# Filter-mixing pipeline of the second stage: where GpSimd waits for ScalarE's PSUM evacuations

A Trainium2 kernel in raw Bass, reviewed for correctness before it was run.

## The reference

~~~python
import numpy as np
import jax
import jax.numpy as jnp
def _softmax(x, axis=-1):
    return jax.nn.softmax(x, axis=axis)
def _gelu(x):
    return jax.nn.gelu(x, approximate=True)
def _silu(x):
    return jax.nn.silu(x)
def _sigmoid(x):
    return jax.nn.sigmoid(x)
def _layernorm(x, axis=-1, eps=1e-05):
    m = jnp.mean(x, axis=axis, keepdims=True)
    v = jnp.var(x, axis=axis, keepdims=True)
    return (x - m) / jnp.sqrt(v + eps)
def _scatter_add(tgt, idx, src, axis=0):
    return tgt.at[idx].add(src)
def _segment_sum(src, seg, n):
    return jax.ops.segment_sum(src, seg, n)
kernel_name = 'mk_seq_postln_d1_jaxref_r4_667b9b'
def setup_inputs(seed: int=0):
    np.random.seed(seed)
    _w = jnp.asarray
    def _L0_attn_setup():
        import jax, jax.numpy as jnp
        import numpy as np
        from jax.scipy.linalg import solve_triangular
        B, L, D, H = (1, 512, 256, 4)
        DK = DV = D // H
        CONV = 4
        FIR_S, FIR_M, FIR_L = (3, 15, 63)
        CHUNK = 32
        def _l2norm(x):
            return x * jax.lax.rsqrt(jnp.sum(x * x, -1, keepdims=True) + 1e-06)
        def _short_conv(x, w):
            K = w.shape[-1]
            l = x.shape[1]
            xp = jnp.pad(x, ((0, 0), (K - 1, 0), (0, 0)))
            y = sum((xp[:, j:j + l, :] * w[:, j] for j in range(K)))
            return jax.nn.silu(y)
        def _fir(x, filt):
            b, l, h, d = x.shape
            K = filt.shape[-1]
            xf = jnp.transpose(x.reshape(b, l, h * d), (0, 2, 1))
            y = jax.lax.conv_general_dilated(xf, filt.reshape(h * d, 1, K), (1,), [(K - 1, 0)], feature_group_count=h * d)
            return jnp.transpose(y, (0, 2, 1)).reshape(b, l, h, d)
        def _delta_rule_chunkwise(q, k, v, beta):
            b, h, Lq, dk = q.shape
            c = CHUNK
            n = Lq // c
            q = _l2norm(q)
            k = _l2norm(k)
            v = v * beta[..., None]
            kb = k * beta[..., None]
            rs = lambda t: t.reshape(b, h, n, c, t.shape[-1])
            qc, kc, vc, kbc = (rs(q), rs(k), rs(v), rs(kb))
            tri_strict = jnp.tril(jnp.ones((c, c), bool), -1)
            A = jnp.where(tri_strict, -(kbc @ jnp.swapaxes(kc, -1, -2)), 0.0)
            eye = jnp.eye(c, dtype=q.dtype)
            M = eye - A
            T = solve_triangular(M, jnp.broadcast_to(eye, M.shape), lower=True)
            u = T @ vc
            w = T @ kbc
            causal = jnp.tril(jnp.ones((c, c), bool))
            def step(S, inp):
                q_i, k_i, u_i, w_i = inp
                attn = jnp.where(causal, q_i @ jnp.swapaxes(k_i, -1, -2), 0.0)
                u_adj = u_i - w_i @ S
                o_i = q_i @ S + attn @ u_adj
                return (S + jnp.swapaxes(k_i, -1, -2) @ u_adj, o_i)
            S0 = jnp.zeros((b, h, dk, v.shape[-1]), q.dtype)
            mv = lambda t: jnp.moveaxis(t, 2, 0)
            _, o = jax.lax.scan(step, S0, (mv(qc), mv(kc), mv(u), mv(w)))
            return jnp.moveaxis(o, 0, 2).reshape(b, h, Lq, -1)
        def _rmsnorm(x, w, eps=1e-05):
            return x * jax.lax.rsqrt(jnp.mean(x * x, -1, keepdims=True) + eps) * w
        key = jax.random.key(seed)
        ks = jax.random.split(key, 16)
        wn = lambda k, shape, s: jax.random.normal(k, shape, jnp.float32) * s
        def fir_init(k, K):
            f = jnp.zeros((H, DV, K), jnp.float32).at[..., -1].set(1.0)
            return f + wn(k, (H, DV, K), 0.01)
        return {'hidden_states': jax.random.normal(ks[0], (B, L, D), jnp.float32), 'Wq': wn(ks[1], (D, D), 0.02), 'Wk': wn(ks[2], (D, D), 0.02), 'Wv': wn(ks[3], (D, D), 0.02), 'Wb': wn(ks[4], (H, D), 0.02), 'conv_q': wn(ks[5], (D, CONV), 0.1), 'conv_k': wn(ks[6], (D, CONV), 0.1), 'conv_v': wn(ks[7], (D, CONV), 0.1), 'fir_s': fir_init(ks[8], FIR_S), 'fir_m': fir_init(ks[9], FIR_M), 'fir_l': fir_init(ks[10], FIR_L), 'gate_w': wn(ks[11], (H, 5, D), 1.0 / np.sqrt(D)), 'gate_b': jnp.zeros((H, 5), jnp.float32), 'log_temp': jnp.zeros((H, 1), jnp.float32), 'eps_param': jnp.full((H, 1), 0.02, jnp.float32), 'norm_w': jnp.ones((DV,), jnp.float32), 'Wo': wn(ks[12], (D, D), 0.02)}
    _L0_attn_in = _L0_attn_setup()
    def _L0_ffn_setup():
        import jax, jax.numpy as jnp
        import numpy as np
        D_IN, D_HID = (256, 1024)
        def _ternary(key, shape):
            return jax.random.randint(key, shape, -1, 2).astype(jnp.float32)
        def _tlin(x, w, s):
            return jnp.einsum('bsi,oi->bso', x, w) * s
        key = jax.random.key(seed)
        ks = jax.random.split(key, 12)
        inv = lambda fan: 1.0 / np.sqrt(fan).astype(np.float32)
        return {'x': jax.random.normal(ks[0], (4, 512, D_IN), dtype=jnp.float32), 'w1_w': _ternary(ks[1], (D_HID, D_IN)), 'w1_s': jax.random.uniform(ks[2], (D_HID,), dtype=jnp.float32) * inv(D_IN), 'w2_w': _ternary(ks[3], (D_HID, D_IN)), 'w2_s': jax.random.uniform(ks[4], (D_HID,), dtype=jnp.float32) * inv(D_IN), 'h1_w': _ternary(ks[5], (D_HID, D_HID)), 'h1_s': jax.random.uniform(ks[6], (D_HID,), dtype=jnp.float32) * inv(D_HID), 'h2_w': _ternary(ks[7], (D_HID, D_HID)), 'h2_s': jax.random.uniform(ks[8], (D_HID,), dtype=jnp.float32) * inv(D_HID), 'w3_w': _ternary(ks[9], (D_IN, D_HID)), 'w3_s': jax.random.uniform(ks[10], (D_IN,), dtype=jnp.float32) * inv(D_HID)}
    _L0_ffn_in = _L0_ffn_setup()
    _d = {'L0_attn_hidden_states': _L0_attn_in['hidden_states'], 'L0_attn_Wq': _L0_attn_in['Wq'], 'L0_attn_Wk': _L0_attn_in['Wk'], 'L0_attn_Wv': _L0_attn_in['Wv'], 'L0_attn_Wb': _L0_attn_in['Wb'], 'L0_attn_conv_q': _L0_attn_in['conv_q'], 'L0_attn_conv_k': _L0_attn_in['conv_k'], 'L0_attn_conv_v': _L0_attn_in['conv_v'], 'L0_attn_fir_s': _L0_attn_in['fir_s'], 'L0_attn_fir_m': _L0_attn_in['fir_m'], 'L0_attn_fir_l': _L0_attn_in['fir_l'], 'L0_attn_gate_w': _L0_attn_in['gate_w'], 'L0_attn_gate_b': _L0_attn_in['gate_b'], 'L0_attn_log_temp': _L0_attn_in['log_temp'], 'L0_attn_eps_param': _L0_attn_in['eps_param'], 'L0_attn_norm_w': _L0_attn_in['norm_w'], 'L0_attn_Wo': _L0_attn_in['Wo'], 'L0_ffn_w1_w': _L0_ffn_in['w1_w'], 'L0_ffn_w1_s': _L0_ffn_in['w1_s'], 'L0_ffn_w2_w': _L0_ffn_in['w2_w'], 'L0_ffn_w2_s': _L0_ffn_in['w2_s'], 'L0_ffn_h1_w': _L0_ffn_in['h1_w'], 'L0_ffn_h1_s': _L0_ffn_in['h1_s'], 'L0_ffn_h2_w': _L0_ffn_in['h2_w'], 'L0_ffn_h2_s': _L0_ffn_in['h2_s'], 'L0_ffn_w3_w': _L0_ffn_in['w3_w'], 'L0_ffn_w3_s': _L0_ffn_in['w3_s']}
    _x0 = _d['L0_attn_hidden_states']
    _d['L0_attn_hidden_states'] = jax.random.normal(jax.random.fold_in(jax.random.key(seed), 1), (4, 2048, 256), dtype=_x0.dtype)
    del _x0
    return _d
def reference(L0_attn_hidden_states, L0_attn_Wq, L0_attn_Wk, L0_attn_Wv, L0_attn_Wb, L0_attn_conv_q, L0_attn_conv_k, L0_attn_conv_v, L0_attn_fir_s, L0_attn_fir_m, L0_attn_fir_l, L0_attn_gate_w, L0_attn_gate_b, L0_attn_log_temp, L0_attn_eps_param, L0_attn_norm_w, L0_attn_Wo, L0_ffn_w1_w, L0_ffn_w1_s, L0_ffn_w2_w, L0_ffn_w2_s, L0_ffn_h1_w, L0_ffn_h1_s, L0_ffn_h2_w, L0_ffn_h2_s, L0_ffn_w3_w, L0_ffn_w3_s):
    def _L0_attn_ref(hidden_states, Wq, Wk, Wv, Wb, conv_q, conv_k, conv_v, fir_s, fir_m, fir_l, gate_w, gate_b, log_temp, eps_param, norm_w, Wo):
        import jax, jax.numpy as jnp
        import numpy as np
        from jax.scipy.linalg import solve_triangular
        B, L, D, H = (1, 512, 256, 4)
        DK = DV = D // H
        CONV = 4
        FIR_S, FIR_M, FIR_L = (3, 15, 63)
        CHUNK = 32
        def _l2norm(x):
            return x * jax.lax.rsqrt(jnp.sum(x * x, -1, keepdims=True) + 1e-06)
        def _short_conv(x, w):
            K = w.shape[-1]
            l = x.shape[1]
            xp = jnp.pad(x, ((0, 0), (K - 1, 0), (0, 0)))
            y = sum((xp[:, j:j + l, :] * w[:, j] for j in range(K)))
            return jax.nn.silu(y)
        def _fir(x, filt):
            b, l, h, d = x.shape
            K = filt.shape[-1]
            xf = jnp.transpose(x.reshape(b, l, h * d), (0, 2, 1))
            y = jax.lax.conv_general_dilated(xf, filt.reshape(h * d, 1, K), (1,), [(K - 1, 0)], feature_group_count=h * d)
            return jnp.transpose(y, (0, 2, 1)).reshape(b, l, h, d)
        def _delta_rule_chunkwise(q, k, v, beta):
            b, h, Lq, dk = q.shape
            c = CHUNK
            n = Lq // c
            q = _l2norm(q)
            k = _l2norm(k)
            v = v * beta[..., None]
            kb = k * beta[..., None]
            rs = lambda t: t.reshape(b, h, n, c, t.shape[-1])
            qc, kc, vc, kbc = (rs(q), rs(k), rs(v), rs(kb))
            tri_strict = jnp.tril(jnp.ones((c, c), bool), -1)
            A = jnp.where(tri_strict, -(kbc @ jnp.swapaxes(kc, -1, -2)), 0.0)
            eye = jnp.eye(c, dtype=q.dtype)
            M = eye - A
            T = solve_triangular(M, jnp.broadcast_to(eye, M.shape), lower=True)
            u = T @ vc
            w = T @ kbc
            causal = jnp.tril(jnp.ones((c, c), bool))
            def step(S, inp):
                q_i, k_i, u_i, w_i = inp
                attn = jnp.where(causal, q_i @ jnp.swapaxes(k_i, -1, -2), 0.0)
                u_adj = u_i - w_i @ S
                o_i = q_i @ S + attn @ u_adj
                return (S + jnp.swapaxes(k_i, -1, -2) @ u_adj, o_i)
            S0 = jnp.zeros((b, h, dk, v.shape[-1]), q.dtype)
            mv = lambda t: jnp.moveaxis(t, 2, 0)
            _, o = jax.lax.scan(step, S0, (mv(qc), mv(kc), mv(u), mv(w)))
            return jnp.moveaxis(o, 0, 2).reshape(b, h, Lq, -1)
        def _rmsnorm(x, w, eps=1e-05):
            return x * jax.lax.rsqrt(jnp.mean(x * x, -1, keepdims=True) + eps) * w
        b, l, d = hidden_states.shape
        q = _short_conv(hidden_states @ Wq.T, conv_q).reshape(b, l, H, DK)
        k = _short_conv(hidden_states @ Wk.T, conv_k).reshape(b, l, H, DK)
        v_direct = _short_conv(hidden_states @ Wv.T, conv_v).reshape(b, l, H, DV)
        beta = jax.nn.sigmoid(hidden_states @ Wb.T)
        tp = lambda t: jnp.transpose(t, (0, 2, 1, 3))
        delta_out = tp(_delta_rule_chunkwise(tp(q), tp(k), tp(v_direct), jnp.transpose(beta, (0, 2, 1))))
        local_s = _fir(v_direct, fir_s)
        local_m = _fir(v_direct, fir_m)
        local_l = _fir(v_direct, fir_l)
        logits = jnp.einsum('bld,hpd->blhp', hidden_states, gate_w) + gate_b
        temp = jnp.exp(log_temp).reshape(1, 1, H, 1)
        probs = jax.nn.softmax(logits / temp, -1)
        eps = jnp.clip(eps_param, 0.0, 0.2).reshape(1, 1, H, 1)
        probs = probs * (1.0 - 5.0 * eps) + eps
        o = probs[..., 0:1] * local_s + probs[..., 1:2] * local_m + probs[..., 2:3] * local_l + probs[..., 3:4] * delta_out + probs[..., 4:5] * v_direct
        o = _rmsnorm(o, norm_w)
        return o.reshape(b, l, H * DV) @ Wo.T
    def _L0_ffn_ref(x, w1_w, w1_s, w2_w, w2_s, h1_w, h1_s, h2_w, h2_s, w3_w, w3_s):
        import jax, jax.numpy as jnp
        import numpy as np
        D_IN, D_HID = (256, 1024)
        def _ternary(key, shape):
            return jax.random.randint(key, shape, -1, 2).astype(jnp.float32)
        def _tlin(x, w, s):
            return jnp.einsum('bsi,oi->bso', x, w) * s
        h = jax.nn.silu(_tlin(x, w1_w, w1_s)) * _tlin(x, w2_w, w2_s)
        h = jax.nn.gelu(_tlin(h, h1_w, h1_s), approximate=False)
        h = jax.nn.gelu(_tlin(h, h2_w, h2_s), approximate=False)
        return _tlin(h, w3_w, w3_s)
    x = L0_attn_hidden_states
    x = _layernorm(x + _L0_attn_ref(x, L0_attn_Wq, L0_attn_Wk, L0_attn_Wv, L0_attn_Wb, L0_attn_conv_q, L0_attn_conv_k, L0_attn_conv_v, L0_attn_fir_s, L0_attn_fir_m, L0_attn_fir_l, L0_attn_gate_w, L0_attn_gate_b, L0_attn_log_temp, L0_attn_eps_param, L0_attn_norm_w, L0_attn_Wo), axis=-1)
    x = _layernorm(x + _L0_ffn_ref(x, L0_ffn_w1_w, L0_ffn_w1_s, L0_ffn_w2_w, L0_ffn_w2_s, L0_ffn_h1_w, L0_ffn_h1_s, L0_ffn_h2_w, L0_ffn_h2_s, L0_ffn_w3_w, L0_ffn_w3_s), axis=-1)
    return x
_drawn_inputs = setup_inputs
def setup_inputs(seed=0):
    import zlib
    import numpy as np
    out = dict(_drawn_inputs(seed))
    spreads = {'L0_attn_gate_b': (0.0, 0.721),
     'L0_attn_log_temp': (0.0, 0.8),
     'L0_attn_eps_param': (0.019999999552965164, 0.6),
     'L0_attn_norm_w': (1.0, 0.2)}
    factors = {'L0_attn_Wb': 4.478,
     'L0_ffn_w1_w': 8.0,
     'L0_ffn_w1_s': 8.0,
     'L0_ffn_w2_w': 8.0,
     'L0_ffn_w2_s': 8.0,
     'L0_ffn_h1_w': 8.0,
     'L0_ffn_h1_s': 8.0,
     'L0_ffn_h2_w': 8.0,
     'L0_ffn_h2_s': 8.0,
     'L0_ffn_w3_w': 8.0,
     'L0_ffn_w3_s': 8.0}
    for name, (base, spread) in spreads.items():
        noise = np.random.default_rng([zlib.crc32(name.encode()), seed]).standard_normal(out[name].shape)
        drawn = base * np.exp(spread * noise) if base else spread * noise
        out[name] = jnp.asarray(drawn.astype(out[name].dtype))
    for name, factor in factors.items():
        out[name] = (out[name] * factor).astype(out[name].dtype)
    return out
~~~

## The kernel before

This version passed the check below.

Parts that the change does not touch are left out, as marked.

~~~python
import concourse.bass as bass
from concourse import mybir
from contextlib import ExitStack
f32 = mybir.dt.float32
f32r = mybir.dt.float32r
i32 = mybir.dt.int32
ALU = mybir.AluOpType
ACT = mybir.ActivationFunctionType
AX = mybir.AxisListType
P = 128
BATCH, SEQ, D, HEADS = 4, 2048, 256, 4
DK = D // HEADS
KT = D // P
STEPS = SEQ // P
TOK = BATCH * P
CONV = 4
HALO = CONV - 1
XW = P + HALO
FIRS = (3, 15, 63)
NF = len(FIRS)
WIN = 64
FIRPAD = 3 * WIN
FCH = 8
CH = 32
NQ = P // CH
BH = BATCH * KT
NS = 2 * BH
GRP = STEPS * NS
SLOTS = GRP * NQ // P
HID = 1024
HT = HID // P
NGATE = HEADS * 5
NRAW = NGATE + HEADS + HEADS
LN_EPS = 1e-5
L2_EPS = 1e-6
C_ID, C_OFF, C_ATT, C_DIAG, C_ONE, C_SEL, C_END = 0, P, 2 * P, 3 * P, 3 * P + CH, 3 * P + 2 * CH, 3 * P + 2 * CH + 2
W1, W2, H1, H2, W3 = 0, KT * HID, 2 * KT * HID, 2 * KT * HID + HT * HID, 2 * KT * HID + 2 * HT * HID
W_END = W3 + HT * D
class Stage:
    def __init__(self, nc, sems):
        self.nc, self.ctx, self.sems = nc, ExitStack(), sems
    def sb(self, name, shape, dt=f32):
        return self.ctx.enter_context(self.nc.sbuf_tensor(name, shape, dt))
    def ps(self, name, shape):
        return self.ctx.enter_context(self.nc.psum_tensor(name, shape, f32))
    def sem(self, name):
        return self.sems.enter_context(self.nc.semaphore(name))
# ... lines 48 to 56 left out
def project(nc, sems, io, keep):
    st = Stage(nc, sems)
    with st.ctx:
# ... lines 60 to 86 left out
        NL = 4
        CB = 3 * KT
        with nc.Block() as block:
# ... lines 90 to 185 left out
            def _(act):
# ... lines 187 to 220 left out
                for p in range(2):
                    act.sem_inc(k_stored[p], 16)
                step(0, 0, 0, False, True)
                step(1, 1, 0, True, True)
# ... lines 225 to 229 left out
            def _(dve):
                dve.wait_ge(loaded, 16 * NL)
                dve.sem_inc(conv_done, 2)
                dve.sem_inc(small_out, 1)
                dve.sem_inc(vtok_out, 1)
                for p in range(2):
                    dve.sem_inc(v_stored[p], 16)
                def convolution(t, cb):
                    dve.wait_ge(tap_done, t * CB + cb + 1)
# ... lines 239 to 267 left out
            @block.gpsimd
            def _(pool):
                nc.gpsimd.memset(zero[:, :, :], 0.0).then_inc(zeroed, 1)
                def squares(t, p, first):
                    pool.wait_ge(silu_done, t * CB + KT)
                    if not first:
                        pool.wait_ge(small_ready, t)
                    nc.gpsimd.tensor_tensor(sq[:, :, :], yT[p][:, 0:KT, :], yT[p][:, 0:KT, :],
                                            ALU.mult).then_inc(sq_done, 1)
                squares(0, 0, True)
                squares(1, 1, False)
                with pool.Fori(1, STEPS // 2) as i:
                    for p in range(2):
                        squares(i * 2 + p, p, False)
def weights_fir(nc, sems, io, keep):
    st = Stage(nc, sems)
    with st.ctx:
# ... lines 285 to 306 left out
        ident = const[:, C_ID:C_ID + P]
        NT = STEPS * BATCH
        NG = DK // FCH
        lgf = lg[:, :, :, :].rearrange("p t h f -> p (t h) f")
        blocks = gdiag[:, :, :].rearrange("p t (s j) -> p (t s) j", j=CH)
        tri = gdiag[:, :, :].rearrange("p t n -> p (t n)").rearrange("p (s i j) -> p s i j", i=CH, j=CH)
        picked = prod[:, :].rearrange("p (g j) -> p g j", j=CH)
        turned_inv = prod[:, :].rearrange("p (s c i) -> p s c i", c=CH, i=CH)
        FIRST = [WIN + 1 - k for k in FIRS]
        gam_ps = conv[0][:, 0, 0:GRP].rearrange("p (g n) -> p g n", g=GRP // P)
        pw_ps = conv[1][:, 0:2, :].rearrange("p b n -> p (b n)")[:, 0:HEADS * NF * WIN]
        def streams(ap):
            return ap.rearrange("p (t b) (k r) -> p t r (b k)", t=STEPS, r=2)
        prm_in, exps, roots = st.sem("p2_prm_in"), st.sem("p2_exps"), st.sem("p2_roots")
        chain, to_exp, to_root, pw_done = st.sem("p2_chain"), st.sem("p2_to_exp"), st.sem("p2_to_root"), st.sem("p2_pw_done")
        diag_picked, masked, pick_used = st.sem("p2_diag_picked"), st.sem("p2_masked"), st.sem("p2_pick_used")
        diag_scaled, diag_stored, tri_in = st.sem("p2_diag_scaled"), st.sem("p2_diag_stored"), st.sem("p2_tri_in")
        inv_done, inv_stored, turned = st.sem("p2_inv_done"), st.sem("p2_inv_stored"), st.sem("p2_turned")
        tables_turned, tables_out = st.sem("p2_tables_turned"), st.sem("p2_tables_out")
        win_in, toe_in, toe_zero = st.pair("p2_win_in"), st.pair("p2_toe_in"), st.sem("p2_toe_zero")
        conv_ready, conv_out, scaled = st.sem("p2_conv_ready"), st.sem("p2_conv_out"), st.sem("p2_scaled")
        two_done, mixed_done, mixed_stored = st.sem("p2_two_done"), st.sem("p2_mixed_done"), st.sem("p2_mixed_stored")
        with nc.Block() as block:
            @block.sync
            def _(sp):
                src = io["prm"]
                sp.dma_start(prm[:, :], bass.AP(tensor=src.tensor, offset=0, ap=[[0, P], [1, NGATE + 2 * HEADS]])).then_inc(prm_in, 16)
                def windows(h, i):
                    e, b = i // BATCH, i % BATCH
                    src = io["v_s"]
                    sp.dma_start(win[h % 2][:, e * NT + b:e * NT + NT:BATCH, :],
                                 bass.AP(tensor=src.tensor, offset=(b * (SEQ + WIN) + e * WIN) * D + h * DK,
                                         ap=[[D, P], [2 * WIN * D, STEPS], [1, DK]])).then_inc(win_in[h % 2], 16)
                def toeplitz(n):
                    for f, k in enumerate(FIRS):
                        src = io["firp"]
                        sp.dma_start(toe[n % 2][FIRST[f]:, :, f, :],
                                     bass.AP(tensor=src.tensor, offset=(n * FCH * NF + f) * FIRPAD + FIRST[f],
                                             ap=[[1, P - FIRST[f]], [NF * FIRPAD, FCH], [1, WIN]])).then_inc(toe_in[n % 2], 16)
                def store(h):
                    sp.wait_ge(mixed_done, (h + 1) * NG + 2)
                    for e in range(2):
                        for b in range(BATCH):
                            dst = io["mix_s"][b].rearrange("(t e m) d -> e t m d", e=2, m=WIN)[e, :, :, h * DK:h * DK + DK]
                            sp.dma_start(dst, mixed[e * NT + b:e * NT + NT:BATCH, :, :]).then_inc(mixed_stored, 16)
                def blocks_out(name, buf):
                    for g in range(GRP // P):
                        sp.dma_start(io[name][g * P:g * P + P].rearrange("n q i j -> n q (i j)"),
                                     buf[:, g:SLOTS:GRP // P, :, :].rearrange("p q i j -> p q (i j)")).then_inc(inv_stored, 16)
                for i in range(2 * BATCH):
                    windows(0, i)
                sp.wait_ge(toe_zero, 2)
                toeplitz(0)
                toeplitz(1)
                for n in range(HEADS * NG):
                    h, g = n // NG, n % NG
                    sp.wait_ge(conv_ready, n + 1)
                    if n + 2 < HEADS * NG:
                        toeplitz(n + 2)
                    if h + 1 < HEADS:
                        windows(h + 1, g)
                    if g == 0 and h:
                        store(h - 1)
                    if n == HEADS * NG - 4:
                        sp.wait_ge(turned, GRP // P)
                        blocks_out("t_s", turned_inv)
                        sp.wait_ge(inv_done, GRP // P)
                        blocks_out("d_s", tri)
                store(HEADS - 1)
                sp.wait_ge(inv_stored, 16 * 2 * (GRP // P))
                sp.wait_ge(mixed_stored, 16 * 2 * BATCH * HEADS + 16)
            @block.tensor
            def _(pe):
                pe.wait_ge(diag_scaled, 1)
                for g in range(GRP // P):
                    nc.tensor.transpose(gam_ps[:, g, :], gam[:, :, :, :].rearrange("p t r s -> p (t r s)")[:, g * P:g * P + P], ident)
                pe.wait_ge(pw_done, 1)
                for h in range(HEADS):
                    for f in range(NF):
                        for e in range(2):
                            part = slice(e * WIN, e * WIN + WIN)
                            c = (h * NF + f) * WIN
                            last = nc.tensor.matmul(pw_ps[part, c:c + WIN], pw[part, h, f, :], ident[part, part],
                                                    start=True, stop=True)
                last.then_inc(tables_turned, 1)
                pe.wait_ge(tables_out, 2)
                with pe.Fori(0, HEADS // 2) as i:
                    for hp in range(2):
                        pe.wait_ge(win_in[hp], i * (32 * BATCH) + 32 * BATCH)
                        for g in range(NG):
                            n = (i * 2 + hp) * NG + g
                            pe.wait_ge(toe_in[g % 2], (n + (2 - g % 2)) * (8 * NF))
                            pe.wait_ge(conv_out, n + 1)
                            for c in range(FCH):
                                last = nc.tensor.matmul(conv[g % 2][:, c // 2, c % 2 * NF * WIN:(c % 2 + 1) * NF * WIN],
                                                        win[hp][:, :, g * FCH + c], toe[g % 2][:, c, :, :],
                                                        start=True, stop=True)
                            last.then_inc(conv_ready, 1)
            @block.scalar
            def _(act):
                act.wait_ge(prm_in, 16)
                nc.scalar.activation(itemp[:, :], prm[:, NGATE:NGATE + HEADS], ACT.Exp, scale=-1.0).then_inc(exps, 1)
                nc.scalar.activation(beta[:, :, :], raw[:, :, NGATE:NGATE + HEADS], ACT.Exp, scale=-1.0).then_inc(exps, 1)
                act.wait_ge(to_exp, 1)
                nc.scalar.activation(lgf, lgf, ACT.Exp).then_inc(exps, 1)
                act.wait_ge(to_root, 1)
                nc.scalar.activation(scales[:, 0, :, :].rearrange("p t (b h) -> p (t b) h", b=BATCH), ssk[:, :, :], ACT.Sqrt)
                nc.scalar.activation(rq[:, :, :], rq[:, :, :], ACT.Sqrt).then_inc(roots, 1)
                act.wait_ge(diag_scaled, 1)
                act.dma_start(io["a_s"], blocks).then_inc(diag_stored, 16)
                act.wait_ge(tables_turned, 1)
                nc.scalar.activation(gamT[:, :, :], gam_ps, ACT.Copy).then_inc(tables_out, 1)
                nc.scalar.activation(pwT[:, :, :].rearrange("p h (f m) -> p (h f) m", m=WIN)[:, :, ::-1],
                                     pw_ps.rearrange("p (n m) -> p n m", m=WIN), ACT.Copy).then_inc(tables_out, 1)
                act.sem_inc(conv_out, 2)
                act.sem_inc(mixed_done, 2)
                act.wait_ge(diag_stored, 16)
                for q in range(NQ):
                    for g in range(GRP // P):
                        act.dma_start(tri[:, q * (GRP // P) + g, :, :],
                                      io["a_s"][q * CH:q * CH + CH, g * P:g * P + P, :].rearrange("i g j -> g i j")
                                      ).then_inc(tri_in, 16)
                with act.Fori(0, HEADS * NG // 2) as i:
                    for j in range(2):
                        n = i * 2 + j
                        act.wait_ge(conv_ready, n + 1)
                        act.wait_ge(mixed_done, n + 1)
                        nc.scalar.activation(outs[j][:, :, :].rearrange("p (k e) n -> p k e n", e=2),
                                             conv[j][:, :, 0:2 * NF * WIN].rearrange("p k (e n) -> p k e n", e=2),
                                             ACT.Copy).then_inc(conv_out, 1)
            @block.vector
            def _(dve):
                n = [0]
                def link(ins):
                    n[0] += 1
                    ins.then_inc(chain, 1)
                    dve.wait_ge(chain, n[0])
                nc.vector.tensor_scalar(rq[:, :, :], raw[:, :, NGATE + HEADS:NRAW], L2_EPS, None, ALU.add)
                nc.vector.tensor_tensor(picked, blocks, bcast_mid(const[:, C_ONE:C_ONE + CH], GRP), ALU.mult).then_inc(diag_picked, 1)
                dve.wait_ge(prm_in, 16)
                link(nc.vector.tensor_tensor(lg[:, :, :, :].rearrange("p t h f -> p t (h f)"), raw[:, :, 0:NGATE],
                                             bcast_mid(prm[:, 0:NGATE], NT), ALU.add))
                dve.wait_ge(exps, 1)
                link(nc.vector.tensor_tensor(lg[:, :, :, :], lg[:, :, :, :],
                                             bcast(bcast_mid(itemp[:, :], NT), 5), ALU.mult))
                link(nc.vector.tensor_reduce(mx[:, :], lgf, AX.X, ALU.max))
                nc.vector.tensor_tensor(lgf, lgf, bcast(mx[:, :], 5), ALU.subtract).then_inc(to_exp, 1)
                link(nc.vector.tensor_scalar(eps[:, :], prm[:, NGATE + HEADS:NGATE + 2 * HEADS], 0.0, 0.2, ALU.max, ALU.min))
                link(nc.vector.tensor_scalar(slope[:, :], eps[:, :], -5.0, 1.0, ALU.mult, ALU.add))
                dve.wait_ge(exps, 2)
                link(nc.vector.tensor_scalar(beta[:, :, :], beta[:, :, :], 1.0, None, ALU.add))
                link(nc.vector.reciprocal(beta[:, :, :], beta[:, :, :]))
                dve.wait_ge(diag_picked, 1)
                link(nc.vector.tensor_reduce(kk[:, :, :, :].rearrange("p t r s -> p (t r s)"), picked, AX.X, ALU.add))
                for par in range(2):
                    last = nc.vector.tensor_scalar(streams(ssk[:, :, :])[:, :, par, :], kk[:, :, par, :], L2_EPS, None, ALU.add)
                last.then_inc(to_root, 1)
                dve.wait_ge(to_root, 1)
                link(nc.vector.reciprocal(half[:, :, :], ssk[:, :, :]))
                link(nc.vector.tensor_tensor(half[:, :, :], half[:, :, :], beta[:, :, :], ALU.mult))
                for par in range(2):
                    last = nc.vector.tensor_copy(gam[:, :, par, :], streams(half[:, :, :])[:, :, par, :])
                link(last)
                dve.wait_ge(masked, 1)
                nc.vector.tensor_tensor(blocks, blocks, bcast(gam[:, :, :, :].rearrange("p t r s -> p (t r s)"), CH),
                                        ALU.mult).then_inc(diag_scaled, 1)
                dve.wait_ge(exps, 3)
                link(nc.vector.tensor_reduce(mx[:, :], lgf, AX.X, ALU.add))
                link(nc.vector.reciprocal(mx[:, :], mx[:, :]))
                link(nc.vector.tensor_tensor(lgf, lgf, bcast(mx[:, :], 5), ALU.mult))
                link(nc.vector.tensor_tensor(lg[:, :, :, :], lg[:, :, :, :], bcast(bcast_mid(slope[:, :], NT), 5), ALU.mult))
                nc.vector.tensor_tensor(pw[:, :, :, :].rearrange("p h f t -> p t h f"), lg[:, :, :, :],
                                        bcast(bcast_mid(eps[:, :], NT), 5), ALU.add).then_inc(pw_done, 1)
                dve.wait_ge(pw_done, 1)
                dve.wait_ge(roots, 1)
                link(nc.vector.reciprocal(rq[:, :, :], rq[:, :, :]))
                nc.vector.tensor_tensor(scales[:, 1, :, :].rearrange("p t (b h) -> p (t b) h", b=BATCH), rq[:, :, :],
                                        pw[:, :, 3, :].rearrange("p h t -> p t h"), ALU.mult)
                def inverse_row(i):
                    pr = prod[:, 0:SLOTS * i * i].rearrange("p (s c j) -> p s c j", s=SLOTS, c=i)
                    a = tri[:, :, i, 0:i]
                    a = bass.AP(tensor=a.tensor, offset=a.offset, ap=[a.ap[0], a.ap[1], [0, i], a.ap[2]])
                    link(nc.vector.tensor_tensor(pr, tri[:, :, 0:i, 0:i].rearrange("p s j c -> p s c j"), a, ALU.mult))
                    link(nc.vector.tensor_reduce(tri[:, :, i:i + 1, 0:i].rearrange("p s o c -> p s (o c)"), pr, AX.X, ALU.add))
                dve.wait_ge(tri_in, 16 * SLOTS)
                link(nc.vector.memset(tri.rearrange("p s i j -> p s (i j)")[:, :, 0:CH * CH:CH + 1], 1.0))
                for i in range(1, CH):
                    inverse_row(i)
                dve.wait_ge(tables_out, 2)
                for g in range(GRP // P):
                    part = tri[:, g:SLOTS:GRP // P, :, :]
                    w = gamT[:, g, :].rearrange("p (q c) -> p q c", q=NQ)
                    nc.vector.tensor_tensor(turned_inv[:, g:SLOTS:GRP // P, :, :], part.rearrange("p q i c -> p q c i"), bcast(w, CH),
                                            ALU.mult).then_inc(turned, 1)
                dve.wait_ge(turned, GRP // P)
                for g in range(GRP // P):
                    part = tri[:, g:SLOTS:GRP // P, :, :]
                    w = gamT[:, g, :]
                    w = bass.AP(tensor=w.tensor, offset=w.offset, ap=[w.ap[0], [CH, NQ], [0, CH], [1, CH]])
                    nc.vector.tensor_tensor(part, part, w, ALU.mult).then_inc(inv_done, 1)
            @block.gpsimd
            def _(pool):
                for i in range(2):
                    nc.gpsimd.memset(toe[i][:, :, :, :], 0.0).then_inc(toe_zero, 1)
                pool.wait_ge(diag_picked, 1)
                nc.gpsimd.tensor_tensor(blocks, blocks, bcast_mid(const[:, C_DIAG:C_DIAG + CH], GRP), ALU.mult).then_inc(masked, 1)
                pool.sem_inc(mixed_stored, 16)
                with pool.Fori(0, HEADS) as h:
                    for g in range(NG):
                        n = h * NG + g
                        part = outs[g % 2][:, :, :].rearrange("p c (f m) -> p f c m", f=NF)
                        pool.wait_ge(conv_out, n + 3)
                        nc.gpsimd.tensor_tensor(outs[g % 2][:, :, :], outs[g % 2][:, :, :],
                                                bcast_mid(pwT[:, bass.ds(h, 1), :].rearrange("p o n -> p (o n)"), FCH),
                                                ALU.mult).then_inc(scaled, 1)
                        pool.wait_ge(scaled, n + 1)
                        nc.gpsimd.tensor_tensor(two[g % 2][:, :, :], part[:, 0, :, :], part[:, 1, :, :], ALU.add).then_inc(two_done, 1)
                        pool.wait_ge(two_done, n + 1)
                        if g == 0:
                            pool.wait_ge(mixed_stored, h * (16 * 2 * BATCH) + 16)
                        nc.gpsimd.tensor_tensor(mixed[:, ::-1, g * FCH:g * FCH + FCH].rearrange("p m c -> p c m"), two[g % 2][:, :, :],
                                                part[:, 2, :, :], ALU.add).then_inc(mixed_done, 1)
def delta(nc, sems, io, keep):
    st = Stage(nc, sems)
    with st.ctx:
        wo = st.sb("wo", [P, KT, D])
        wo_raw = st.sb("wo_raw", [P, KT, D])
        norm_w = st.sb("norm_w", [P, 1])
        power = st.sb("power", [P, NS])
        head_eps = st.sb("head_eps", [P, NS])
        ln_eps = st.sb("ln_eps", [P, BATCH])
        qk = [st.sb(f"qk{i}", [P, 2 * KT, TOK]) for i in range(2)]
        ktok = [st.sb(f"kt{i}", [P, BATCH, D]) for i in range(2)]
        vtok = [st.sb(f"vt{i}", [P, BATCH, D]) for i in range(2)]
        xres = [st.sb(f"xres{i}", [P, BATCH, D]) for i in range(2)]
        mix = [st.sb(f"mix{i}", [P, BATCH, D]) for i in range(2)]
        ddiag = [st.sb(f"ddiag{i}", [P, NS, P]) for i in range(2)]
        tdiag = [st.sb(f"tdiag{i}", [P, NS, P]) for i in range(2)]
        lt = st.sb("lt", [P, NS, P])
        nmat = st.sb("nmat", [P, NS, P])
        r1 = st.sb("r1", [P, NS, P])
        r2 = st.sb("r2", [P, NS, P])
        tt = [st.sb(f"tt{i}", [P, NS, P]) for i in range(2)]
        att = [st.sb(f"att{i}", [P, NS, P]) for i in range(2)]
        v2 = [st.sb(f"v2{i}", [P, NS, DK]) for i in range(2)]
        x0 = st.sb("x0", [P, BH, 2, DK])
        us = st.sb("us", [P, BH, 2, DK])
        S = st.sb("S", [P, BH, 2, DK])
        o = st.sb("o", [P, BH, 2, DK])
        osq = st.sb("osq", [P, BH, 2, DK])
        ss = st.sb("ss", [P, NS])
        oT = st.sb("oT", [P, KT, TOK])
        y = [st.sb(f"y{i}", [P, BATCH, D]) for i in range(2)]
        stats = st.sb("stats", [P, BATCH, 6])
        mv = st.sb("mv", [P, BATCH, 2])
        rstd = st.sb("rstd", [P, BATCH])
        R = [st.ps(f"R{i}", [P, 4, P]) for i in range(4)]
        X = [st.ps(f"X{i}", [P, BH // 2, 2, DK]) for i in range(2)]
        Y = [st.ps(f"Y{i}", [P, BH // 2, 2, DK]) for i in range(2)]
        SI = Y[0][:, :, :, :].rearrange("p s r d -> p (s r) d")
        const, scales = keep["const"], keep["scales"]
        ident = const[:, C_ID:C_ID + P]
        off_mask, att_mask = const[:, C_OFF:C_OFF + P], const[:, C_ATT:C_ATT + P]
        def rounds(pre, tail):
            k, n, q, a, b, c = ([(kind, g, "act" if kind == "N" else "dve") for g in range(4)] for kind in "KNQABC")
            t, w = ([(kind, g, "act" if kind == "T" else "dve") for g in range(2)] for kind in "TW")
            return (k if pre else []) + (t if tail else []) + (n if pre else []) + (w if tail else []) + (q + a + b + c if pre else [])
        PRE, FULL, LAST = rounds(True, False), rounds(True, True), rounds(False, True)
        def used(seq, engine, n=None):
            return sum(e == engine for _, _, e in seq[:n])
        power_set, par_in, wo_done, s_zero, d_zero = (st.sem(f"p3_{n}") for n in ("power_set", "par_in", "wo_done", "s_zero", "d_zero"))
        qk_in, kt_in, vt_in, x_in, mix_in, d_in = (st.pair(f"p3_{n}_in") for n in ("qk", "kt", "vt", "x", "mix", "d"))
        round_ready, dve_out, act_out = st.sem("p3_round_ready"), st.sem("p3_dve_out"), st.sem("p3_act_out")
        x_ready, x_done, y_ready, u_done = (st.sem(f"p3_{n}") for n in ("x_ready", "x_done", "y_ready", "u_done"))
        o_ready, s_ready, s_done, o_done = (st.sem(f"p3_{n}") for n in ("o_ready", "s_ready", "s_done", "o_done"))
        v2_done, direct_done, prep_done = st.sem("p3_v2_done"), st.sem("p3_direct_done"), st.sem("p3_prep_done")
        mixed, sq_done, ss_done, rs_done, on_done, st_done, pool_link = (
            st.sem(f"p3_{n}") for n in ("mixed", "sq_done", "ss_done", "rs_done", "on_done", "st_done", "pool_link"))
        y_done, var_done, rstd_done, x1_done = (st.sem(f"p3_{n}") for n in ("y_done", "var_done", "rstd_done", "x1_done"))
        x1_stored = st.pair("p3_x1_stored")
        NPRE, NFULL = len(PRE), len(FULL)
        MID = STEPS - 2
        def base(t, seq_count):
            pre, full = seq_count(PRE), seq_count(FULL)
            return (t - 1) * full + 2 * pre if isinstance(t, int) else t * full + (2 * pre - full)
        def dve_base(t):
            return base(t, lambda s: used(s, "dve"))
        def act_base(t):
            return base(t, lambda s: used(s, "act"))
        with nc.Block() as block:
            @block.sync
            def _(sp):
                sp.dma_start(wo_raw[:, :, :], io["w_o"]).then_inc(par_in, 16)
                sp.dma_start(norm_w[:, :], io["norm_w"]).then_inc(par_in, 16)
                def load(t, p):
                    sp.dma_start(qk[p][:, :, :], row(io["qk_s"], t)).then_inc(qk_in[p], 16)
                    sp.wait_ge(d_zero, 4)
                    for q in range(NQ):
                        part = slice(q * CH, q * CH + CH)
                        sp.dma_start(ddiag[p][part, :, part], io["d_s"][bass.ds(t * NS, NS), q].rearrange("s i j -> i s j")).then_inc(d_in[p], 16)
                        sp.dma_start(tdiag[p][part, :, part], io["t_s"][bass.ds(t * NS, NS), q].rearrange("s i j -> i s j")).then_inc(d_in[p], 16)
                    sp.dma_start(vtok[p][:, :, :], io["v_s"][:, bass.ds(t * P + WIN, P), :].rearrange("b p d -> p b d")).then_inc(vt_in[p], 16)
                    sp.dma_start(ktok[p][:, :, :], row(io["k_s"], t)).then_inc(kt_in[p], 16)
                def load_mix(t, p):
                    sp.dma_start(mix[p][:, :, :], io["mix_s"][:, bass.ds(t * P, P), :].rearrange("b p d -> p b d")).then_inc(mix_in[p], 16)
                def load_x(t, p):
                    sp.dma_start(xres[p][:, :, :], io["x"][:, bass.ds(t * P, P), :].rearrange("b p d -> p b d")).then_inc(x_in[p], 16)
                def next_loads(t, p):
                    sp.wait_ge(s_ready, t + 1)
                    load(t + 2, p)
                    sp.wait_ge(mixed, t + 1)
                    load_mix(t + 2, p)
                def store(t, p):
                    sp.wait_ge(x1_done, t + 1)
                    sp.dma_start(row(io["x1_s"], t), y[p][:, :, :]).then_inc(x1_stored[p], 16)
                for t in range(2):
                    load(t, t)
                    load_mix(t, t)
                    load_x(t, t)
                next_loads(0, 0)
                with sp.Fori(0, MID // 2 - 1) as i:
                    for j in range(2):
                        t = i * 2 + 1 + j
                        next_loads(t, 1 - j)
                        store(t - 1, j)
                        load_x(t + 1, j)
                t = MID - 1
                next_loads(t, 1)
                for t in range(MID - 1, MID + 1):
                    store(t - 1, (t - 1) % 2)
                    load_x(t + 1, (t + 1) % 2)
                for t in range(STEPS - 2, STEPS):
                    store(t, t % 2)
                for p in range(2):
                    sp.wait_ge(x1_stored[p], 8 * STEPS + 16)
            @block.tensor
            def _(pe):
                def bank_free(seq, r, dve0, act0):
                    if r >= 4:
                        before, engine = seq[:r - 3], seq[r - 4][2]
                        pe.wait_ge(dve_out if engine == "dve" else act_out, (dve0 if engine == "dve" else act0) + used(before, engine))
                    elif not isinstance(dve0, int) or dve0:
                        pe.wait_ge(dve_out, dve0 - 3 + r)
                def empties(seq, kind, g):
                    r = next(i for i, x in enumerate(seq) if x[:2] == (kind, g))
                    return used(seq, seq[r][2], r + 1)
                def run(kinds, seq, t, p, n, tp, dve0, act0):
                    for r, (kind, g, _) in enumerate(seq):
                        if kind not in kinds:
# ... lines 656 to 801 left out
            def _(dve):
                nc.vector.memset(S[:, :, :, :], 0.0).then_inc(s_zero, 1)
                dve.wait_ge(par_in, 32)
                nc.vector.tensor_scalar(wo[:, :, :], wo_raw[:, :, :], norm_w[:, 0:1], None, ALU.mult).then_inc(wo_done, 1)
                dve.sem_inc(s_done, 2)
                dve.sem_inc(o_done, 2)
                for p in range(2):
                    dve.sem_inc(x1_stored[p], 16)
                def evacuate(kind, seq, round0, p):
                    for g in range(4):
# ... lines 812 to 908 left out
            @block.gpsimd
            def _(pool):
                for p in range(2):
                    for buf in (ddiag[p], tdiag[p]):
# ... lines 913 to 915 left out
                nc.gpsimd.memset(power[:, :], -0.5).then_inc(power_set, 1)
                pool.wait_ge(power_set, 1)
                def prep(t, p, n):
                    pool.wait_ge(vt_in[p], n * 16 + 16)
                    sk = scales[:, 0, bass.ds(t, 1), :].rearrange("p o s -> p (o s)")
                    by_head = vtok[p][:, :, :].rearrange("p b (h d) -> p (b h) d", h=HEADS)
                    nc.gpsimd.tensor_tensor(v2[p][:, :, :], by_head, bcast(sk, DK), ALU.mult).then_inc(v2_done, 1)
                    dir_ = vtok[p][:, :, :].rearrange("p b (h d) -> p b h d", h=HEADS)
                    p4 = keep["pw"][:, :, 4, bass.ds(t * BATCH, BATCH)].rearrange("p h b -> p b h")
                    pool.wait_ge(v2_done, t + 1)
                    nc.gpsimd.tensor_tensor(dir_, dir_, bcast(p4, DK), ALU.mult).then_inc(direct_done, 1)
                    pool.wait_ge(mix_in[p], n * 16 + 16)
                    pool.wait_ge(direct_done, t + 1)
                    nc.gpsimd.tensor_tensor(mix[p][:, :, :], mix[p][:, :, :], vtok[p][:, :, :], ALU.add).then_inc(prep_done, 1)
                def norm(t, links):
                    pool.wait_ge(ss_done, t + 1)
                    nc.gpsimd.tensor_tensor(ss[:, :], ss[:, :], head_eps[:, :], ALU.add).then_inc(pool_link, 1)
                    pool.wait_ge(pool_link, links)
                    nc.gpsimd.tensor_tensor(ss[:, :], ss[:, :], power[:, :], ALU.pow).then_inc(rs_done, 1)
                def tail(t, links):
                    pool.wait_ge(var_done, t + 1)
                    nc.gpsimd.tensor_tensor(rstd[:, :], mv[:, :, 1:2].rearrange("p b o -> p (b o)"), ln_eps[:, :],
                                            ALU.add).then_inc(pool_link, 1)
                    pool.wait_ge(pool_link, links)
                    nc.gpsimd.tensor_tensor(rstd[:, :], rstd[:, :], power[:, 0:BATCH], ALU.pow).then_inc(rstd_done, 1)
                prep(0, 0, 0)
                prep(1, 1, 0)
                norm(0, 1)
                with pool.Fori(0, MID // 2) as i:
                    for j in range(2):
                        t = i * 2 + 1 + j
                        pool.wait_ge(x_done, t * 2)
                        prep(t + 1, j, i + 1)
                        norm(t, t * 2)
# ... lines 950 to 954 left out
def round_weights(nc, sems, io, wr, flag, total):
    st = Stage(nc, sems)
    with st.ctx:
        CW = 2048
        NCH = W_END // CW
        NRAWS = 4
# ... lines 961 to 1001 left out
def ffn(nc, sems, io, keep):
    outer = Stage(nc, sems)
    with outer.ctx:
# ... lines 1005 to 1015 left out
        B = [outer.ps(f"B{i}", [P, TOK]) for i in range(4)]
        O = outer.ps("O", [P, BATCH, D])
        T = outer.ps("T", [P, KT, TOK])
# ... lines 1019 to 1037 left out
        BLOCKS = 3 * HT
        F0 = 4
        SLOTS_T = 4 * HT
        WBLOCKS = 3 * HT + KT
# ... lines 1042 to 1047 left out
        with nc.Block() as block:
# ... lines 1049 to 1212 left out
            def _(dve):
                dve.wait_ge(par_in, 32)
                dve.sem_inc(f_ready, F0)
                dve.sem_inc(o_free, 1)
                dve.sem_inc(blk_used, 2)
                for p in range(2):
                    dve.sem_inc(out_stored[p], 16)
                def split(t):
                    dve.wait_ge(xh_done, t + 1)
# ... lines 1222 to 1292 left out
            @block.gpsimd
            def _(pool):
                nc.gpsimd.memset(ln_eps[:, :], LN_EPS)
                nc.gpsimd.memset(power[:, :], -0.5).then_inc(power_set, 1)
                pool.wait_ge(power_set, 1)
                def tail(t):
                    pool.wait_ge(var_done, t + 1)
                    nc.gpsimd.tensor_tensor(rstd[:, :], mv[:, :, 1:2].rearrange("p b o -> p (b o)"), ln_eps[:, :],
                                            ALU.add).then_inc(rs_link, 1)
                    pool.wait_ge(rs_link, t + 1)
                    nc.gpsimd.tensor_tensor(rstd[:, :], rstd[:, :], power[:, :], ALU.pow).then_inc(rstd_done, 1)
                def emit(general):
                    with pool.Fori(0, STEPS) as t:
                        tail(t)
                either(pool, emit)
def build(nc, io):
    sems = ExitStack()
# ... lines 1310 to 1355 left out
SCRATCH = {
# ... lines 1357 to 1366 left out
def kernel(**inputs):
# ... lines 1368 to 1372 left out
    io = {k[3:]: nc.dram_tensor(k, v.shape, f32, kind="ExternalInput").ap() for k, v in arrays.items()}
    for k, shape in SCRATCH.items():
        io[k] = nc.dram_tensor(k, shape, f32).ap()
    io["out"] = nc.dram_tensor("out", (BATCH, SEQ, D), f32, kind="ExternalOutput").ap()
# ... lines 1377 to 1380 left out
~~~

## The change

The FIR loop hands each evacuated `outs` buffer from ScalarE to GpSimd through `conv_out`. The new code moves the GpSimd wait one trip ahead. It waits for group 0 once before the loop, and then inside trip `n` it waits for group `n + 1` just before the final add, so the next trip's scaling can start without a wait of its own. ScalarE adds one closing increment after its loop so that the last trip's look-ahead wait has a value to meet.

~~~diff
--- before.py
+++ after.py
@@ -433,8 +433,10 @@
                         act.wait_ge(mixed_done, n + 1)
                         nc.scalar.activation(outs[j][:, :, :].rearrange("p (k e) n -> p k e n", e=2),
                                              conv[j][:, :, 0:2 * NF * WIN].rearrange("p k (e n) -> p k e n", e=2),
                                              ACT.Copy).then_inc(conv_out, 1)
+                act.wait_ge(conv_out, HEADS * NG + 2)
+                act.sem_inc(conv_out, 1)
             @block.vector
             def _(dve):
                 n = [0]
                 def link(ins):
@@ -510,19 +512,20 @@
                     nc.gpsimd.memset(toe[i][:, :, :, :], 0.0).then_inc(toe_zero, 1)
                 pool.wait_ge(diag_picked, 1)
                 nc.gpsimd.tensor_tensor(blocks, blocks, bcast_mid(const[:, C_DIAG:C_DIAG + CH], GRP), ALU.mult).then_inc(masked, 1)
                 pool.sem_inc(mixed_stored, 16)
+                pool.wait_ge(conv_out, 3)
                 with pool.Fori(0, HEADS) as h:
                     for g in range(NG):
                         n = h * NG + g
                         part = outs[g % 2][:, :, :].rearrange("p c (f m) -> p f c m", f=NF)
-                        pool.wait_ge(conv_out, n + 3)
                         nc.gpsimd.tensor_tensor(outs[g % 2][:, :, :], outs[g % 2][:, :, :],
                                                 bcast_mid(pwT[:, bass.ds(h, 1), :].rearrange("p o n -> p (o n)"), FCH),
                                                 ALU.mult).then_inc(scaled, 1)
                         pool.wait_ge(scaled, n + 1)
                         nc.gpsimd.tensor_tensor(two[g % 2][:, :, :], part[:, 0, :, :], part[:, 1, :, :], ALU.add).then_inc(two_done, 1)
                         pool.wait_ge(two_done, n + 1)
+                        pool.wait_ge(conv_out, n + 4)
                         if g == 0:
                             pool.wait_ge(mixed_stored, h * (16 * 2 * BATCH) + 16)
                         nc.gpsimd.tensor_tensor(mixed[:, ::-1, g * FCH:g * FCH + FCH].rearrange("p m c -> p c m"), two[g % 2][:, :, :],
                                                 part[:, 2, :, :], ALU.add).then_inc(mixed_done, 1)
~~~

## The check

The check is the build for the chip, then a run in the instruction-level simulator with its race detector on. The run must end, and the outputs must be finite and agree with the reference within bounds. The ways it can end:

A. it passes
B. a data race: two accesses to the same memory (SBUF, PSUM or DRAM) that nothing orders, a PSUM bank conflict among them
C. a semaphore race: a wait that different increments can meet, or an increment or clear that is not ordered with a wait and can change what the wait sees
D. deadlock or hang: instructions wait on each other for ever, whether the build finds the cycle, the simulator stops, or the run times out
E. NaN or inf turns up in an output or on the way
F. wrong values: finite, but they differ from the reference by more than the check allows
G. a read of memory that was never written or still holds another tile's data, or an access out of bounds
H. the build refuses the kernel: no space, an operand or instruction that the hardware rules do not allow, or a check of the builder such as low-precision accumulation
I. the chip stops the program with an error

## The review, before the run

Constants: `NG = DK // FCH` = 8 and `HEADS * NG` = 32, so groups run n = 0..31. `GRP // P` = 2.

**Counts on `conv_out`.** ScalarE starts with `act.sem_inc(conv_out, 2)`, and each activation adds 1. Activation n therefore leaves the value n+3, and the last leaves 34.
- The wait before the loop, `pool.wait_ge(conv_out, 3)`, means activation 0 is done.
- The wait in trip n, `pool.wait_ge(conv_out, n + 4)`, means activation n+1 is done.
- At n = 31 it asks for 35. ScalarE supplies that with `act.wait_ge(conv_out, HEADS * NG + 2)` (34) followed by `act.sem_inc(conv_out, 1)`. The total is 35, which matches exactly.

**Closing increment.** A sequencer increment could run ahead of an activation still in flight. The wait for 34 stops that, so 35 cannot appear before activation 31 completes. PE's largest wait is 32, and it passes before matmul group 31, which activation 31 needs. The extra increment cannot release PE early.

**Read after write on `outs`.** The scaling in trip n has no wait of its own. Trip n-1 already waited for n+3, which is activation n, and trip 0 is covered by the wait before the loop. The waits precede the scaling in GpSimd program order, including across the `Fori` back edge, because `n = h * NG + g` is continuous over heads.

**Write after read on `outs`.** Activation n+2 refills `outs[n % 2]` after `mixed_done` reaches n+3. With the initial 2, that means mixed add n is done. That add follows the `scaled` and `two_done` waits of the same trip, so all readers have finished.

**Reuse of `two`.** The `two` add of trip n overwrites what mixed add n-2 read. Trip n-1's wait proves activation n, which waited for `mixed_done` n+1, so mixed add n-2 is done. The transitive order survives the move.

**`pwT`.** GpSimd has no direct wait on `tables_out`. `conv_out` 3 comes from activation 0, which needs `conv_ready` 1, which PE gives only after `pe.wait_ge(tables_out, 2)`. The wait before the loop keeps that chain.

**Deadlock, the place that deserves the least trust.** Mixed add n now needs activation n+1.
- Activation n+1 needs `mixed_done` n+2, which is mixed add n-1, and `conv_ready` n+2. It does not need mixed add n, so two `outs` buffers suffice.
- PE group n+1 needs `conv_out` n+2, which is activation n-1, and its Toeplitz tile, which SP issued in its iteration n-1.
- Head boundary, for example n = 7: activation 8 needs PE group 8, which needs `win_in[1]` at 128. The eight `windows(1, g)` loads go out in SP iterations 0..7, each gated only by `conv_ready`.
- SP iteration 8 calls `store(0)`, which waits for `mixed_done` 10, i.e. mixed add 7. That needs activation 8, whose PE group 8 SP has already seen finish. The tile for group 10 is issued before this store.
- GpSimd trip 8 waits for activation 9, then for `mixed_stored` 144. PE group 9's tile went out in SP iteration 7. `store(0)` needs only mixed add 7. No cycle.
- SP iteration 28 waits for `turned` and `inv_done`. VectorE's path to those does not use `mixed_done` or the GpSimd loop.
- At the tail, activation 31 needs `mixed_done` 32, which is mixed add 29. Then 35 is posted, mixed add 31 runs, and `store(3)` sees 34.

**`mixed` buffer.** The `mixed_stored` wait at g == 0 still precedes the head's first write into `mixed`.

**PSUM.** The activations and PE waits on `conv[0]` and `conv[1]` are unchanged.

**Semaphore races.** GpSimd could already see a value one higher than it asked for. All `conv_out` increments come from ScalarE in order.

**Values, shapes and space.** Operands, dtypes and allocations are untouched.

A 93%, B 2%, C 2%, D 2%, E 0%, F 0.5%, G 0%, H 0.5%, I 0%.

Forecast: A

## The result

The version passed the check.

## An earlier try

An earlier version of this change failed with a semaphore race:

~~~text
SemaphoreRace: Pool (I-2117) waits for semaphore $149 p2_conv_out >= 34, which can be met by Activation (I-1841) (incremented it to 34) and also by Activation (I-1844) (incremented it to 35): on hardware the wait may pass after either.
~~~

From that version to this one:

~~~diff
--- before.py
+++ after.py
@@ -428,18 +428,19 @@
                                       ).then_inc(tri_in, 16)
                 with act.Fori(0, HEADS * NG // 2) as i:
                     for j in range(2):
                         n = i * 2 + j
                         act.wait_ge(conv_ready, n + 1)
                         act.wait_ge(mixed_done, n + 1)
                         nc.scalar.activation(outs[j][:, :, :].rearrange("p (k e) n -> p k e n", e=2),
                                              conv[j][:, :, 0:2 * NF * WIN].rearrange("p k (e n) -> p k e n", e=2),
                                              ACT.Copy).then_inc(conv_out, 1)
+                act.wait_ge(conv_out, HEADS * NG + 2)
                 act.sem_inc(conv_out, 1)
             @block.vector
             def _(dve):
                 n = [0]
                 def link(ins):
                     n[0] += 1
                     ins.then_inc(chain, 1)
                     dve.wait_ge(chain, n[0])
                 nc.vector.tensor_scalar(rq[:, :, :], raw[:, :, NGATE + HEADS:NRAW], L2_EPS, None, ALU.add)
~~~

## Which parts matter

Each of these was run through the same check:

- the change without its part at lines 437 to 437 (from `@block.vector`) of the kernel before: deadlocked ("DeadlockException: Deadlock detected! / simulate(): machine quiescent with 6 timeline(s) still parked — deadlock: /   core 0 I-1529: parked on SemWait { wait: SyncWait { sync_type: semaphore, id: 152, ant_name: Some("p2_mixed_done"), wait_mode: sem_ge_imm, wait_value: Some(34), wait_reg: None }, receive_overhead_ns: 0 }")
- the change without its part at lines 514 to 514 (from `with pool.Fori(0, HEADS) as h:`) of the kernel before: read memory that it had not written, or went out of bounds ("RuntimeError: Attempt to read data for sbuf tensor outs0 (id: 45) accessed memory that's uninitialized")
- the change without its part at lines 518 to 518 (from `pool.wait_ge(conv_out, n + 3)`) of the kernel before: passed the check

## Why

The change turns a wait for the current group into a look-ahead of one group. It depends on the counts on `conv_out`. `HEADS * NG` is 32, and ScalarE starts the count with `act.sem_inc(conv_out, 2)`, so activation n leaves n + 3 and activation 31 leaves 34.

**First trip.** Scaling in trip n now has no wait of its own in that trip. Trip 0 is covered only by `pool.wait_ge(conv_out, 3)` before the loop, which means that activation 0 has filled `outs[0]`. The run without that line decides this: it stopped with "Attempt to read data for sbuf tensor outs0 (id: 45) accessed memory that's uninitialized".

**Later trips.** Trip n - 1 takes `pool.wait_ge(conv_out, n + 4)` before its final add, at its own n, which is n + 3 in the next trip's numbering. That proves activation n before trip n scales `outs[n % 2]`. The old `pool.wait_ge(conv_out, n + 3)` would now ask for a value already seen, and the run that kept it beside the new wait also passed. Asking for n + 3 at the new place would leave the next scaling unordered with its activation (not run).

**Last trip.** At n = 31 the look-ahead asks for 35, and the activations stop at 34. The closing `act.sem_inc(conv_out, 1)` supplies the missing one. The run without the two added ScalarE lines deadlocked.

The printed line shows a wait for `p2_mixed_done` at 34, the value that `store(HEADS - 1)` asks of SP. By the counts, GpSimd stands in trip 31 at its wait for 35, in front of the add that would take `mixed_done` from 33 to 34. SP stands after its loop, in that store. GpSimd waits for an increment that no instruction makes, and SP waits for GpSimd. GpSimd's own parked line is not printed.

**The closing increment itself.** The earlier try had the increment without `act.wait_ge(conv_out, HEADS * NG + 2)`. The detector reported that the Pool wait ">= 34" "can be met by Activation (I-1841)" and "also by Activation (I-1844)". GpSimd asks for 34 in trip 30, to learn that activation 31 is done.

The Trainium skill, "PSUM — Partial Sum Buffer", explains the danger: a sequencer instruction waits only for earlier ones to be dispatched, not completed. With activation 31 in flight the count is 33. An unguarded increment makes it 34, and trip 31 could scale `outs[1]` before it is refilled. With the guard, only activation 31 can produce 34, and only the closing increment can produce 35.

**No cycle through the two buffers.** Mixed add n now needs activation n + 1. That activation waits for `mixed_done` n + 2, which is mixed add n - 1, and not for add n. One more trip of look-ahead would need activation n + 2, which waits for add n in the same trip, and that would be a deadlock (not run).

**Head boundary.** `store(0)` needs mixed add 7, which needs activation 8. SP reaches that store only after `sp.wait_ge(conv_ready, n + 1)` with n = 8, so PE group 8 has already finished. The Toeplitz load for group 10 is issued before the store.

**Not settled.** No run drops the `n + 4` wait, so its need follows from the counts alone. No run measures whether the moved wait saves time.

## On a chip

The pass says nothing about speed. The Trainium skill, "GPSIMD Engine Reference", says GpSimd shares its SBUF interfaces with VectorE, and VectorE works on the triangular inverses in the same block, so whether the earlier wait shortens the stage is open. The ordering that the change needs rests on semaphore waits in the code, and no chip run is shown.

## The review in hindsight

The forecast was right. The count that decided it was "The total is 35, which matches exactly", together with the trace that activation n+1 "does not need mixed add n". The runs with a part left out agree with both, and the review's point on the guard matches the earlier try.

The statement made about the guard is true, but it does not name the value at risk: "The wait for 34 stops that, so 35 cannot appear before activation 31 completes." With activation 31 outstanding, the count is at most 33 plus the closing 1, so 35 could not appear early even without the guard. The value that could appear early is 34, which is what trip 30 waits for. The review checked trip 31's wait against the new increment, but not trip 30's.

The line under semaphore races, "All `conv_out` increments come from ScalarE in order", is also too weak as a ground. In the earlier try both increments came from Activation and the detector still reported a race. What orders them is the explicit `act.wait_ge(conv_out, HEADS * NG + 2)`.

## What to carry to other kernels

When a wait moves one trip ahead, check both ends: the first trip needs its own wait before the loop, and the last trip, if it still takes the look-ahead wait, needs an increment for a value that the producer would not otherwise reach. An extra closing increment that pads a count must, where an earlier wait asks for the last real value, be ordered after the completion of the last real one, even on the same engine (here by a wait), or it can meet that earlier wait. Test the padding increment against the wait one below the final value as well as the final one.
